# A change to a kernel

A Trainium2 kernel in raw Bass. Each change is traced through the code before it is run; then its result is given, and at the end why.

## The inputs

From the reference program:

~~~python
kernel_name = 'mk_flamingo_gated_d1_seqx_r4_2a2c68'
~~~

The reference program's inputs, by name, type and shape:

~~~text
x: float32 [4, 1024, 256]
ctx_1024: float32 [4, 77, 256]
g_xattn: float32 [1]
g_ffn: float32 [1]
L0_xattn_W_q: float32 [256, 256]
L0_xattn_b_q: float32 [256]
L0_xattn_W_k: float32 [256, 256]
L0_xattn_b_k: float32 [256]
L0_xattn_W_v: float32 [256, 256]
L0_xattn_b_v: float32 [256]
L0_xattn_W_o: float32 [256, 256]
L0_xattn_b_o: float32 [256]
L0_ffn_ln_g: float32 [256]
L0_ffn_ln_b: float32 [256]
L0_ffn_Wr: float32 [256, 7]
L0_ffn_W1: float32 [7, 256, 1024]
L0_ffn_W3: float32 [7, 256, 1024]
L0_ffn_W2: float32 [7, 1024, 256]
L0_ffn_W1s: float32 [256, 1024]
L0_ffn_W3s: float32 [256, 1024]
L0_ffn_W2s: float32 [1024, 256]
~~~

## The kernel

This version passes the check below. Parts that the changes do not touch are left out, as marked.

~~~python
from contextlib import ExitStack
import concourse.bass as bass
import concourse.mybir as mybir
F32 = mybir.dt.float32
F32R = mybir.dt.float32r
I32 = mybir.dt.int32
U32 = mybir.dt.uint32
ALU = mybir.AluOpType
ACT = mybir.ActivationFunctionType
AX = mybir.AxisListType
P = 128
B, S, D = 4, 1024, 256
SK = 77
H, DH = 16, 16
FF = 1024
E = 7
# ... lines 17 to 19 left out
N = 512
TT = N // P
NB = T // N
# ... lines 23 to 29 stand in the diff
NTT = T // P
NSL = E * NR
WCOLS = KD * FF
PIECE = 512
NPIECE = 3 * WCOLS // PIECE
RING = 4
# ... lines 36 to 39 left out
OHB = 4
# ... lines 41 to 48 left out
    def at(self, n):
        return isinstance(self.n, int) and self.n == n
# ... lines 51 to 74 left out
    for half in range(2):
# ... lines 76 to 89 left out
def period(do, b):
    n, f = b.next(), b.prev()
    def nxt(step, *args):
        do(step, n, *args)
# ... lines 94 to 97 left out
    nxt("keys")
    do("scores", b, 0)
    do("scores", b, 1)
    if b.at(1):
        do("logits", f)
# ... lines 103 to 111 stand in the diff
    nxt("stack")
    do("norm2", b)
    down(0)
    down(1)
    nxt("maxima", 0)
# ... lines 117 to 124 left out
    nxt("maxima", 1)
    up(6)
    nxt("maxima", 2)
# ... lines 128 to 192 left out
    def do(step, *args):
        if step in steps:
            steps[step](*args)
# ... lines 196 to 202 left out
    last_period(do, end)
def with_experts(eng, expert):
    with eng.Fori(0, E // 2) as i:
# ... lines 206 to 215 stand in the diff
    return min(max(m, 0) * each, 2 * NTT), min(max(m + 1, 0) * each, 2 * NTT)
def max_banks(b, t):
    if b.at(0):
# ... lines 219 to 230 left out
        self.eng, self.sem, self.base, self.k = eng, sem, base, 0
# ... lines 232 to 236 left out
def build(nc, a, out):
# ... lines 238 to 240 left out
    def sb(name, shape, dt=F32):
        return ctx.enter_context(nc.sbuf_tensor(name, shape, dt))
    KB = 256
    AR = sb("split_operands", [P, 142 * KB], F32R)
    def ar(off_kb, *dims):
        n = 1
        for d in dims:
            n *= d
        v = AR[:, off_kb * KB:off_kb * KB + n]
        names = "abcd"[:len(dims)]
        if len(dims) == 1:
            return v
        return v.rearrange(f"p ({' '.join(names)}) -> p {' '.join(names)}", **dict(zip(names, dims)))
    W0 = ar(0, 2, 3, WCOLS)
    W1_ = ar(48, 2, 3, WCOLS)
    wat = ar(48, 2, 4, KD, D)
    xT = ar(64, 2, KD, N)
    qT = ar(72, 2, KD, N)
    qst = ar(80, NPAIR, N)
    kst = ar(96, NPAIR, 2, SK)
    kbd = ar(101, KD, 8, SK)
    hTs = [ar(130, 2, KD, N), ar(106, 2, KD, N)]
    gT = ar(114, 2, RING, N)
    ctx_s = ar(114, 2, KD, B * SK)
# ... lines 265 to 271 stand in the diff
        for d in dims:
            n *= d
        v = AF[:, off_kb * KB:off_kb * KB + n]
        names = "abcd"[:len(dims)]
        if len(dims) == 1:
# ... lines 277 to 284 stand in the diff
    att = zb.rearrange("p a b -> p (a b)").rearrange("p (k n) -> p k n", k=KD)
    sil = [af(40, N), af(42, N)]
    xn = af(44, TT, D)
    gf = sb("hidden", [P, 2, N])
    stage = [af(0, WCOLS), af(8, WCOLS)]
    xg = af(16, NR, D)
    ye = af(22, NR, D)
    rc = sb("recip_den", [P, N])
    hf = rc
    watt_stage = af(8, 4, 2 * D)
    sh_stage = [af(32, WCOLS // 2), af(40, WCOLS // 2), gf.rearrange("p a n -> p (a n)")]
    ctx_f = af(36, KD, B, SK)
    ident = sb("ident", [P, P])
    mones = sb("ones", [P, P])
    lower = sb("earlier_tokens", [P, P])
# ... lines 300 to 306 stand in the diff
    lnb = sb("ln_bias", [P, KD])
    wrf = sb("router_raw", [P, KD, E])
    gx = sb("gate_x", [P, 1])
    gy = sb("gate_f", [P, 1])
    tgx = sb("tanh_gate_x", [P, 1])
    tgf = sb("tanh_gate_f", [P, 1])
    passed = sb("all_set", [P, 1])
    nhalf = sb("minus_half", [P, TT])
    stt = [sb(f"bn_parts{j}", [P, TT, 6]) for j in range(2)]
    mv = [sb(f"mean_var{j}", [P, TT, 2]) for j in range(2)]
    vs = [sb(f"var_scaled{j}", [P, TT]) for j in range(2)]
    rstd = [sb(f"rstd{j}", [P, TT]) for j in range(2)]
    mx = sb("row_max", [P, TT, H])
    tabg = sb("gather_table", [P, NSL], I32)
    tabs = sb("scatter_table", [P, NSL], I32)
    tabw = sb("gate_table", [P, NSL])
    gidx = sb("gather_now", [P, NR], I32)
    sidx = [sb("scatter_now0", [P, NR], I32), sb("scatter_now1", [P, NR], I32)]
    gw = [sb("gates_now0", [P, NR]), sb("gates_now1", [P, NR])]
    bank = [ctx.enter_context(nc.psum_tensor(f"bank{j}", [P, 512], F32)) for j in range(8)]
    kscr = nc.dram_tensor("k_scratch", (2, D, B * SK), F32).ap()
    zscr = nc.dram_tensor("z_scratch", (T, D), F32).ap()
    at = {}
# ... lines 330 to 334 left out
        at[region_kb] = off + n
# ... lines 336 to 340 left out
    r_lg, r_tmp, r_em8 = (rt(16, NTT, E) for _ in range(3))
    r_oh = rt(16, 2, NTT, E)
    r_tot, r_inc = (rt(16, 2 * NTT, E) for _ in range(2))
# ... lines 344 to 346 left out
    r_iota = rt(24, P)
    r_steps = rt(24, NR)
# ... lines 349 to 355 stand in the diff
    scores_ready exp_done pv_done recip_done attn_done ah_ready al_ready oproj_ready x1_ready mv2_ready rstd2_pre rstd2_ready
    z_ready z_stored zT_ready hh_ready hf_ready hl_ready lg_ready lgs_ready lgT_ready lg_done
    a_ready b_ready sil_done gmul_done gh_ready gl_ready acc_ready acc_done out_stored0 out_stored1
# ... lines 359 to 361 left out
    sig = {n: sem(n) for n in names}
    stage_loaded = [sig["stage_loaded0"], sig["stage_loaded1"]]
    shared_loaded = [sig[f"shared_loaded{j}"] for j in range(3)]
    x_loaded = [sig["x_loaded0"], sig["x_loaded1"]]
# ... lines 366 to 375 left out
           a["L0_ffn_W3s"].rearrange("(k p) f -> p k f", p=P),
           a["L0_ffn_W2s"].rearrange("(k p) d -> p k d", p=P)]
# ... lines 378 to 384 stand in the diff
    def apart(eng):
        eng.sem_inc(sig["passed"], 1)
    block = ctx.enter_context(nc.Block())
    @block.sync
    def _(sp):
        sp.sem_inc(out_stored[1], 16)
        for k in range(KD):
            sp.dma_start(ctx_f[:, k], a["ctxT"].rearrange("b (k p) t -> k p b t", p=P)[k]).then_inc(sig["ctx_loaded"], 16)
# ... lines 393 to 398 stand in the diff
            n_const += 1
            sp.dma_start(dst, src, allow_slow_non_contiguous=small).then_inc(sig["consts_loaded"], 16)
        load_attention(1, sig["wk_loaded"])
        sp.dma_start(xb[0], x_rows[0]).then_inc(x_loaded[0], 16)
        sp.dma_start(bk[:, :], a["L0_xattn_b_k"].rearrange("(k p) -> p k", p=P), allow_slow_non_contiguous=True)\
          .then_inc(sig["bk_loaded"], 16)
        load_attention(0, sig["wq_loaded"])
        const(bq[:, :], a["L0_xattn_b_q"].rearrange("(k p) -> p k", p=P), small=True)
        const(tbo[:, :], a["L0_xattn_b_o"].partition_broadcast(P))
        const(gx[:, :], a["g_xattn"].partition_broadcast(P))
        const(gy[:, :], a["g_ffn"].partition_broadcast(P))
        sp.dma_start(xb[1], x_rows[1]).then_inc(x_loaded[1], 16)
        const(bvb[:, :], a["L0_xattn_b_v"].partition_broadcast(SK))
        const(wrf[:, :, :], a["L0_ffn_Wr"].rearrange("(k p) e -> p k e", p=P))
# ... lines 413 to 420 stand in the diff
                sp.dma_start(kscr[j].rearrange("(k p) t -> p k t", p=P), k_s[:, j].bitcast(F32)).then_inc(sig["k_stored"], 16)
        def load_shared(h):
            if h >= 3:
                sp.wait_ge(sig["wsplit_lo"], NSTEP0 + 2 * (h - 2))
            m, part = h // 2, h % 2
            kk = wsv[m].shape[1] // 2
            sp.dma_start(sh_stage[h % 3].rearrange("p (k f) -> p k f", k=kk), wsv[m][:, part * kk:(part + 1) * kk])\
# ... lines 428 to 430 left out
        def load_more_shared(b, half):
            if b.at(0) and half == 0:
                for h in range(3, 6):
                    load_shared(h)
        def load_keys(b):
            if b.c == 0:
                bt = b.i
                sp.wait_ge(sig["zeros_ready"], 1)
                sp.wait_ge(sig["m_done"], b.n * TT)
                kd = kscr.rearrange("s (g j d) (b t) -> s j d g b t", g=KD, j=8, b=B)
                for j in range(8):
                    src = k_s[16 * j:16 * j + 16, 0, :, 0:SK].bitcast(F32) if b.at(0) else kd[0, j, :, :, bt, :]
                    sp.dma_start(kbd[16 * j:16 * j + 16, :, j, :].bitcast(F32), src).then_inc(sig["kbd_loaded"], 16)
                sp.wait_ge(sig["k_stored"], 32)
                sp.wait_ge(sig["scores_ready"], b.n * NPAIR)
# ... lines 446 to 450 left out
        def stack_queries(b):
            sp.wait_ge(sig["qh_ready"], (b.n + 1) * KD)
            if b.at(1):
                sp.wait_ge(sig["scores_ready"], NPAIR)
            for r in range(4):
                for base in (0, 64):
                    sp.dma_start(qst[base:base + 32, r::4, :].bitcast(F32), q_of(b)[32 * r:32 * r + 32, 0].bitcast(F32)).then_inc(sig["qst_loaded"], 16)
            sp.wait_ge(sig["ql_ready"], (b.n + 1) * KD)
            for r in range(4):
                sp.dma_start(qst[32:64, r::4, :].bitcast(F32), q_of(b)[32 * r:32 * r + 32, 1].bitcast(F32)).then_inc(sig["qst_loaded"], 16)
        def stack_maxima(b):
            sp.wait_ge(sig["mtr_ready"], b.n + 1)
            for r0, r1, loaded in ((0, 2, sig["qst_loaded"]), (2, NPAIR, sig["qst_rest_loaded"])):
                sp.dma_start(qst[96:112, r0:r1, :].bitcast(F32),
                             mtr[:, :].bitcast(F32).unsqueeze(1).broadcast_to([H, r1 - r0, N])).then_inc(loaded, 16)
        def store_z(b):
            sp.wait_ge(sig["z_ready"], (b.n + 1) * TT)
            sp.dma_start(z_rows[b.n], zb).then_inc(sig["z_stored"], 16)
            if not (b.at(NB - 2) or b.at(NB - 1)):
                sp.dma_start(xb[b.c], x_rows[b.n + 2]).then_inc(x_loaded[b.c], 16)
        def store_out(b):
            if b.at(NB - 1):
                return
            sp.wait_ge(sig["acc_done"], (b.n + 1) * TT)
            sp.dma_start(out_rows[b.n], x1[b.c]).then_inc(out_stored[b.c], 16)
        def load_weights(e):
            for j in range(3):
                sp.wait_ge(sig["wsplit_lo"], (e.n * 3 + 3 + j) * NSTEP0)
                buf, _ = matrix(e, j)
                sp.dma_start(stage[buf].rearrange("p (k f) -> p k f", k=wv[j].shape[2]), wv[j][e.n])\
                  .then_inc(stage_loaded[buf], 16)
# ... lines 482 to 492 left out
        for c in range(2):
            sp.wait_ge(out_stored[c], 16 * NB // 2 + 16 * c)
        sp.wait_ge(sig["scattered"], 16 * NR * E)
    @block.gpsimd
    def _(pool):
        st = Steps(pool, sig["pool_const"], 0)
        def do(ins):
            st.did(ins)
            st.wait()
        pool.sem_inc(sig["ye_free"], 1)
        do(pool.memset(ident[:, :], 0.0))
        pool.affine_select(out=ident[:, :], in_=ident[:, :], compare_op=ALU.not_equal, fill=1.0, base=0,
                           pattern=[[-1, P]], channel_multiplier=1).then_inc(sig["ident_ready"], 1)
# ... lines 506 to 508 left out
        do(pool.affine_select(out=kneg, in_=kneg.bitcast(F32), compare_op=ALU.not_equal, fill=-1.0, base=0,
                              pattern=[[-1, H], [0, SK]], channel_multiplier=1))
        pool.memset(passed[:, :], 0.0).then_inc(sig["zeros_ready"], 1)
        do(pool.memset(nhalf[:, :], -0.5))
        do(pool.memset(mones[:, :], 1.0))
# ... lines 514 to 522 stand in the diff
            pool.wait_ge(sig["mv_ready"], b.n + 1)
            apart(pool)
            pool.tensor_scalar(vs[0][:, :], mv[0][:, :, 1], EPS, None, ALU.add).then_inc(sig["rstd_pre"], 1)
# ... lines 526 to 529 left out
            for t in range(TT):
                pool.tensor_tensor(xb[b.c][:, t], xb[b.c][:, t], tbo[:, :], ALU.add).then_inc(sig["xb_ready"], 1)
# ... lines 532 to 537 left out
        def attention_lo(b, half):
            if half == 0:
# ... lines 540 to 542 left out
            for k in range(KD):
                pool.wait_ge(sig["ah_ready"], b.n * KD + k + 1)
                aT = q_of(b)
                pool.tensor_tensor(aT[:, 1, k], att[:, k], aT[:, 0, k].bitcast(F32), ALU.subtract)\
                    .then_inc(sig["al_ready"], 1)
        def stationary_values(b):
            if b.c == 0:
# ... lines 550 to 561 stand in the diff
            apart(pool)
            pool.tensor_scalar(vs[1][:, :], mv[1][:, :, 1], 1.0 + EPS, EPS * EPS, ALU.mult, ALU.add)\
                .then_inc(sig["rstd2_pre"], 1)
            pool.wait_ge(sig["rstd2_pre"], b.n + 1)
            pool.tensor_tensor(rstd[1][:, :], vs[1][:, :], nhalf[:, :], ALU.pow).then_inc(sig["rstd2_ready"], 1)
        def route_const(ch):
            if ch > 0:
                return
            pool.wait_ge(sig["lg_done"], NB)
            pool.wait_ge(sig["z_stored"], 16 * NB)
            pool.iota(r_em8, pattern=[[0, NTT], [1, E]], base=-8, channel_multiplier=0,
# ... lines 573 to 586 left out
        def onehot_values():
# ... lines 588 to 590 left out
            for n in range(0, 2 * NTT, OHV):
# ... lines 592 to 596 left out
                pool.tensor_tensor(v[:, :, 1], v[:, :, 1], wide(gall[:, n:n + OHV]), ALU.mult).then_inc(sig["oh_val"], 1)
# ... lines 598 to 610 left out
        def expert(e):
# ... lines 612 to 614 left out
            for half in range(2):
                pool.wait_ge(sig["acc_done"], T // P + (e.n * 2 + half + 1) * (NR // 2))
# ... lines 617 to 625 left out
    def _(act):
        def split_attention(j):
            act.copy(wat[:, 0, j], watt_stage[:, j]).then_inc(sig["wsplit_hi"], 1)
        def project_keys():
            act.wait_ge(sig["ctx_loaded"], 16 * KD)
            act.copy(ctx_s[:, 0], ctx_f.rearrange("p k b t -> p k (b t)")).then_inc(sig["ctx_hi"], 1)
            act.wait_ge(sig["wk_loaded"], 16)
            split_attention(1)
            act.wait_ge(sig["wq_loaded"], 16)
            split_attention(0)
            act.wait_ge(sig["bk_loaded"], 16)
            for k in range(KD):
                act.wait_ge(sig["kps_ready"], k + 1)
                act.activation(k_s[:, 0, k], bank[k][:, 0:B * SK], ACT.Identity, bias=bk[:, k:k + 1])\
                   .then_inc(sig["k_hi"], 1)
            act.wait_ge(sig["consts_loaded"], 16 * NCONST)
# ... lines 642 to 650 stand in the diff
            for j in range(2):
                m, col = h // 2, (h % 2 * 2 + j) * PIECE
                act.copy(W0[:, 0, m, col:col + PIECE], sh_stage[h % 3][:, j * PIECE:(j + 1) * PIECE])\
                   .then_inc(sig["wsplit_hi"], 1)
        def transpose_x(b):
            for k in range(KD):
                act.wait_ge(sig["xT_ready"], b.n * KD + k + 1)
                act.copy(xT[:, 0, k], bank[6 + k][:, :]).then_inc(sig["xh_ready"], 1)
# ... lines 659 to 663 left out
        def maxima_T(b):
            act.wait_ge(sig["mT_ready"], b.n + 1)
            if b.at(1):
                act.wait_ge(sig["qst_loaded"], 16 * NQST)
                act.wait_ge(sig["qst_rest_loaded"], 16)
# ... lines 669 to 678 stand in the diff
                exps(b, p)
        def scores(b, half):
            for p in range(2 + 2 * half, 4 + 4 * half):
                exps(b, p)
                if b.at(0):
# ... lines 684 to 690 stand in the diff
            act.copy(q_of(b)[:, 0, 1], att[:, 1]).then_inc(sig["ah_ready"], 1)
        def transpose_z(b):
            for k in range(KD):
                act.wait_ge(sig["zT_ready"], b.n * KD + k + 1)
                act.activation(hTs[b.c][:, 0, k], bank[z_bank(b) + k][:, :], ACT.Identity, bias=lnb[:, k:k + 1],
# ... lines 696 to 702 stand in the diff
        def up(b, f):
            if f >= 1:
                hidden_hi(b, f - 1)
# ... lines 706 to 711 left out
        def split_piece(e, n):
            m, j = n // 4, n % 4
            buf, loaded = matrix(e, m)
            if j == 0:
                act.wait_ge(stage_loaded[buf], loaded)
            dst = (W1_ if e.c == 0 else W0)[:, 0, m, j * PIECE:(j + 1) * PIECE]
            act.copy(dst, stage[buf][:, j * PIECE:(j + 1) * PIECE]).then_inc(sig["wsplit_hi"], 1)
        def xe_hi(e, g):
            k, half = g % KD, g // KD
            ps = bank[XE_BANK[g] if e.at(0) else 7]
            act.wait_ge(sig["xeT_ready"], e.n * 4 + g + 1)
            act.activation(xe[e.c][:, 0, k, half * HALF:(half + 1) * HALF], ps[:, 0:HALF], ACT.Identity,
                           bias=lnb[:, k:k + 1], scale=lng[:, k:k + 1]).then_inc(sig["xe_hi"], 1)
# ... lines 725 to 729 left out
        def count():
            act.wait_ge(sig["r_onehots"], 1)
            act.activation(r_e2, r_d, ACT.Exp).then_inc(sig["rexp_done"], 1)
# ... lines 733 to 736 left out
        def store_last(b):
            if b.at(NB - 1):
                act.wait_ge(sig["acc_done"], NB * TT)
# ... lines 740 to 749 left out
        def expert(e):
            base = NB * NF + e.n * 2 * NF
            for n in range(2 * NF + 1):
                if n >= 1:
                    act.wait_ge(sig["gmul_done"], base + n)
                    act.copy(gT[:, 0, (n - 1) % RING, 0:HALF], gf[:, (n - 1) % 2, 0:HALF]).then_inc(sig["gh_ready"], 1)
# ... lines 756 to 765 left out
    def _(dve):
        def split_attention(n, j):
            dve.wait_ge(sig["wsplit_hi"], n + 1)
            dve.tensor_tensor(wat[:, 1, j], watt_stage[:, j], wat[:, 0, j].bitcast(F32), ALU.subtract)\
               .then_inc(sig["wsplit_lo"], 1)
# ... lines 771 to 776 left out
        def keys_lo():
# ... lines 778 to 783 left out
            dve.tensor_scalar(tbo[:, :], tbo[:, :], tgx[:, 0:1], None, ALU.mult).then_inc(sig["tbo_ready"], 1)
# ... lines 785 to 794 left out
        def norm_stats(st, which, src, ready):
# ... lines 796 to 799 left out
            for t in range(TT):
                last = dve.bn_aggr(mv[which][:, t], stt[which][:, t])
                if t < TT - 1:
                    st.did(last)
            last.then_inc(ready, 1)
        def norm(b):
# ... lines 806 to 813 left out
            for t in range(TT):
                dve.tensor_scalar(xn[:, t], xb[b.c][:, t], mv[0][:, t, 0:1], rstd[0][:, t:t + 1], ALU.subtract, ALU.mult)\
# ... lines 816 to 827 left out
        def maxima(b, t):
            dve.wait_ge(sig["m_ready"], b.n * TT + t + 1)
            for j, (h0, h1) in enumerate(MAX_HEADS):
                last = dve.tensor_reduce(mx[:, t, h0:h1],
                                         bank[max_banks(b, t)[j]][:, 0:(h1 - h0) * SK].rearrange("p (h t) -> p h t", t=SK), AX.X, ALU.max)
# ... lines 833 to 847 stand in the diff
            dve.wait_ge(out_stored[b.c], b.i * 16 + 16 * b.c)
            for t in range(TT):
                dve.wait_ge(sig["oproj_ready"], b.n * TT + t + 1)
                dve.scalar_tensor_tensor(out=x1[b.c][:, t], in0=bank[project_bank(b, t)][:, 0:D], scalar=tgx[:, 0:1],
                                         in1=xb[b.c][:, t], op0=ALU.mult, op1=ALU.add).then_inc(sig["x1_ready"], 1)
# ... lines 853 to 856 left out
        def norm2(b):
# ... lines 858 to 860 left out
            for t in range(TT):
                dve.tensor_scalar(zb[:, t], x1[b.c][:, t], mv[1][:, t, 0:1], rstd[1][:, t:t + 1], ALU.subtract, ALU.mult)\
                   .then_inc(sig["z_ready"], 1)
        def transpose_z(b):
            for k in range(KD):
                dve.wait_ge(sig["hl_ready"], b.n * KD + k)
                dve.wait_ge(sig["hh_ready"], b.n * KD + k + 1)
                dve.tensor_scalar(hf[:, :], bank[z_bank(b) + k][:, :], lng[:, k:k + 1], lnb[:, k:k + 1], ALU.mult, ALU.add)\
                   .then_inc(sig["hf_ready"], 1)
                dve.wait_ge(sig["hf_ready"], b.n * KD + k + 1)
                dve.tensor_tensor(hTs[b.c][:, 1, k], hf[:, :], hTs[b.c][:, 0, k].bitcast(F32), ALU.subtract)\
                   .then_inc(sig["hl_ready"], 1)
# ... lines 873 to 879 stand in the diff
               .then_inc(sig["gl_ready"], 1)
        def up(b, f):
# ... lines 882 to 887 left out
            dve.tensor_tensor(gf[:, f % 2], bank[(2 * f + 1) % 3][:, :], sil[f % 2], ALU.mult)\
# ... lines 889 to 891 left out
        def shared_out(b):
            for t in range(TT):
                dve.wait_ge(sig["acc_ready"], b.n * TT + t // 2 * 2 + 2)
                dve.scalar_tensor_tensor(out=x1[b.c][:, t], in0=bank[6 + t // 2][:, t % 2 * D:t % 2 * D + D],
                                         scalar=tgf[:, 0:1], in1=x1[b.c][:, t], op0=ALU.mult, op1=ALU.add)\
                   .then_inc(sig["acc_done"], 1)
        rst = Steps(dve, sig["route_step"], 0)
        def do(ins):
            rst.did(ins)
            rst.wait()
        def choose(ch):
            fl = lambda v: v.rearrange("p t e -> p (t e)")
            bc = lambda v: v.unsqueeze(2).broadcast_to([P, NTT, E])
            if ch == 0:
                dve.wait_ge(sig["lg_done"], NB)
# ... lines 907 to 940 left out
        def slots():
# ... lines 942 to 949 left out
            last = dve.scalar_tensor_tensor(out=r_lo, in0=r_ge, scalar=1e6, in1=r_lo, op0=ALU.mult, op1=ALU.add)
            last.then_inc(sig["slots_ready"], 1)
# ... lines 952 to 974 left out
        def xe_lo(e, g):
            k, half = g % KD, g // KD
# ... lines 977 to 996 left out
        def split_piece(e, n):
            m, j = n // 4, n % 4
            buf, _ = matrix(e, m)
# ... lines 1000 to 1004 left out
        def y_out(e, half):
# ... lines 1006 to 1008 left out
            for t in range(NR // 2):
                dve.wait_ge(sig["acc_ready"], T // P + (e.n * 2 + half) * (NR // 2) + t + 1)
                r = half * (NR // 2) + t
                dve.tensor_scalar(ye[0:RT, r, :], bank[4 + t][0:RT, 0:D], gw[e.c][0:RT, r:r + 1], None, ALU.mult)\
                   .then_inc(sig["acc_done"], 1)
        def expert(e):
            base = NB * NF + e.n * 2 * NF
            dve.wait_ge(sig["acc_done"], T // P + e.n * NR)
# ... lines 1017 to 1020 left out
            for n in range(2 * NF + 1):
# ... lines 1022 to 1026 left out
                if n < 2 * NF:
# ... lines 1028 to 1030 left out
                    dve.tensor_tensor(gf[:, n % 2, 0:HALF], bank[2 * (n % 2) + 1][:, 0:HALF], sil[n % 2][:, 0:HALF],
                                      ALU.mult).then_inc(sig["gmul_done"], 1)
# ... lines 1033 to 1041 left out
    def _(pe):
        def three(o, lhs, rhs, first, last):
            pe.matmul(o, lhs[0], rhs[0], start=first, stop=False)
            pe.matmul(o, lhs[0], rhs[1], start=False, stop=False)
            return pe.matmul(o, lhs[1], rhs[0], start=False, stop=last)
        def project_keys():
            pe.wait_ge(sig["ctx_lo"], 1)
            pe.wait_ge(sig["wsplit_lo"], 1)
            for m in range(KD):
                for k in range(KD):
                    last = three(bank[m][:, 0:B * SK], [wat[:, j, 1, k, m * P:(m + 1) * P] for j in range(2)],
                                 [ctx_s[:, j, k] for j in range(2)], k == 0, k == KD - 1)
                last.then_inc(sig["kps_ready"], 1)
        def project_values():
            pe.wait_ge(sig["wsplit_lo"], NSTEP0 - 1)
            for b in range(B):
                if b >= 2:
                    pe.wait_ge(sig["v_ready"], b - 1)
                for k in range(KD):
                    last = three(bank[2 + b % 2][0:SK, 0:D], [ctx_s[:, j, k, b * SK:(b + 1) * SK] for j in range(2)],
                                 [wat[:, j, 2, k] for j in range(2)], k == 0, k == KD - 1)
                last.then_inc(sig["vps_ready"], 1)
# ... lines 1064 to 1071 stand in the diff
                        pe.wait_ge(sig["xn_ready"], b.n * TT + t + 1)
                    mm = pe.transpose(bank[6 + k][:, t * P:(t + 1) * P], xn[:, t, k * P:(k + 1) * P], ident[:, :])
                mm.then_inc(sig["xT_ready"], 1)
        def queries(b):
# ... lines 1076 to 1078 left out
            elif b.at(1):
# ... lines 1080 to 1082 left out
            for m in range(KD):
                for k in range(KD):
                    mm = three(bank[4 + m][:, :], [wat[:, j, 0, k, m * P:(m + 1) * P] for j in range(2)],
                               [xT[:, j, k] for j in range(2)], k == 0, k == KD - 1)
                mm.then_inc(sig["q_ready"], 1)
        def maxima(b, t):
            if b.at(0):
# ... lines 1090 to 1094 left out
                elif t >= 2:
                    pe.wait_ge(sig["m_done"], t - 1)
            elif b.at(1):
                pe.wait_ge(sig["m_done"], TT + max(t - 1, 0))
                if t == 0:
                    pe.wait_ge(sig["ql_ready"], 2 * KD)
            else:
                pe.wait_ge(sig["m_done"], b.n * TT + t)
                if t == 0:
                    pe.wait_ge(sig["x1_ready"], b.n * TT)
                    pe.wait_ge(sig["ql_ready"], (b.n + 1) * KD)
                    if b.c == 0:
                        pe.wait_ge(sig["kbd_loaded"], (b.i + 1) * 128)
                if t == 1:
                    pe.wait_ge(sig["lg_done"], b.n)
            for j, (h0, h1) in enumerate(MAX_HEADS):
                for k in range(KD):
                    g0, g1 = max(h0, 8 * k), min(h1, 8 * k + 8)
                    if g0 < g1:
                        mm = pe.matmul(bank[max_banks(b, t)[j]][:, (g0 - h0) * SK:(g1 - h0) * SK], q_of(b)[:, 0, k, t * P:(t + 1) * P],
                                       kbd[:, k, g0 - 8 * k:g1 - 8 * k, :], start=True, stop=True)
            mm.then_inc(sig["m_ready"], 1)
        def maxima_T(b):
            pe.wait_ge(sig["m_done"], (b.n + 1) * TT)
            for t in range(TT):
# ... lines 1120 to 1139 stand in the diff
            mm.then_inc(sig["scores_ready"], 1)
        def first_scores(b):
            pe.wait_ge(sig["qst_loaded"], (b.n + 1) * 16 * NQST)
# ... lines 1143 to 1147 left out
            else:
                pe.wait_ge(sig["gmul_done"], (b.n - 1) * NF)
            for p in range(2):
# ... lines 1151 to 1164 stand in the diff
                banks = 2 if b.at(0) else 3
                if t >= banks:
                    pe.wait_ge(sig["x1_ready"], b.n * TT + t - banks + 1)
                for k in range(KD):
                    mm = three(bank[project_bank(b, t)][:, 0:D], [q_of(b)[:, j, k, t * P:(t + 1) * P] for j in range(2)],
                               [wat[:, j, 3, k] for j in range(2)], k == 0, k == KD - 1)
                mm.then_inc(sig["oproj_ready"], 1)
        def transpose_z(b):
            if b.at(0):
                pe.wait_ge(sig["m_done"], 2 * TT)
            elif not b.at(NB - 1):
                pe.wait_ge(sig["m_done"], (b.n + 1) * TT + 1)
            for k in range(KD):
                for t in range(TT):
                    if k == 0:
                        pe.wait_ge(sig["z_ready"], b.n * TT + t + 1)
                    mm = pe.transpose(bank[z_bank(b) + k][:, t * P:(t + 1) * P], zb[:, t, k * P:(k + 1) * P], ident[:, :])
                mm.then_inc(sig["zT_ready"], 1)
        def logits(b):
            if b.at(0):
                pe.wait_ge(sig["wr_ready"], 1)
# ... lines 1186 to 1199 stand in the diff
                pe.wait_ge(sig["wsplit_lo"], 4 * NSTEP0)
            for w, ready in ((0, sig["a_ready"]), (1, sig["b_ready"])):
# ... lines 1202 to 1205 left out
                for k in range(KD):
                    mm = three(bank[(2 * f + w) % 3][:, :],
                               [W0[:, j, w, k * FF + f * P:k * FF + (f + 1) * P] for j in range(2)],
                               [hTs[b.c][:, j, k] for j in range(2)], k == 0, k == KD - 1)
                mm.then_inc(ready, 1)
        def down(b, f):
            pe.wait_ge(sig["gl_ready"], b.n * NF + f + 1)
            for t in range(TT):
                o = bank[6 + t // 2][:, t % 2 * D:t % 2 * D + D]
                lhs = [gT[:, j, f % RING, t * P:(t + 1) * P] for j in range(2)]
                rhs = [W0[:, j, 2, f * D:(f + 1) * D] for j in range(2)]
                pe.matmul(o, lhs[0], rhs[0], start=(f == 0 and t % 2 == 0), stop=False, skip_group_check=True)
                pe.matmul(o, lhs[0], rhs[1], start=False, stop=False, skip_group_check=True)
                mm = pe.matmul(o, lhs[1], rhs[0], start=False, stop=(f == NF - 1), skip_group_check=True)
                if f == NF - 1:
                    mm.then_inc(sig["acc_ready"], 1)
        def count():
            pe.wait_ge(sig["r_onehots"], 1)
            oh = r_oh.rearrange("p c t e -> p (c t e)")
            pe.matmul(bank[3][:, 0:2 * NTT * E], lower[:, :], oh, start=True, stop=True).then_inc(sig["r_counts"], 1)
            pe.matmul(bank[4][:, 0:2 * NTT * E], mones[:, :], oh, start=True, stop=True).then_inc(sig["r_counts"], 1)
        def place(k, part):
            for n in range(*placed(k, part)):
                pe.wait_ge(sig["oh_row"], n + 1)
                pe.wait_ge(sig["oh_val"], 2 * (n // OHV + 1))
                mm = pe.matmul(bank[5][0:RT, 0:2 * NSL], r_row[:, n % OHB],
                               r_val[n // OHV % 2][:, n % OHV].rearrange("p a b -> p (a b)"),
                               start=(n == 0), stop=(n == 2 * NTT - 1))
                mm.then_inc(sig["oh_used"], 1)
        def xpose(e, g):
            k, half = g % KD, g // KD
# ... lines 1237 to 1240 left out
            for t in range(NR // 2):
                mm = pe.transpose(ps[:, t * RT:(t + 1) * RT], xg[0:RT, half * (NR // 2) + t, k * P:(k + 1) * P],
                                  ident[0:RT, 0:RT])
            mm.then_inc(sig["xeT_ready"], 1)
# ... lines 1245 to 1252 left out
        def expert(e):
            base = NB * NF + e.n * 2 * NF
            w = W1_ if e.c == 0 else W0
            def down(n):
                half, f = n // NF, n % NF
                pe.wait_ge(sig["gl_ready"], base + n + 1)
                if f == 0:
                    pe.wait_ge(sig["acc_done"], T // P + (e.n * 2 + half) * (NR // 2))
                for t in range(NR // 2):
                    mm = three(bank[4 + t][0:RT, 0:D], [gT[:, j, n % RING, t * RT:(t + 1) * RT] for j in range(2)],
                               [w[:, j, 2, f * D:(f + 1) * D] for j in range(2)], f == 0, f == NF - 1)
                    if f == NF - 1:
                        mm.then_inc(sig["acc_ready"], 1)
# ... lines 1266 to 1269 left out
            for n in range(2 * NF):
                half, f = n // NF, n % NF
# ... lines 1272 to 1275 left out
                for m, ready in ((0, sig["a_ready"]), (1, sig["b_ready"])):
                    for k in range(KD):
                        mm = three(bank[2 * (n % 2) + m][:, 0:HALF],
# ... lines 1279 to 1281 left out
                    mm.then_inc(ready, 1)
# ... lines 1283 to 1300 left out
    for name, src in [*INS.items(), *((n, n) for n in SAME)]:
# ... lines 1302 to 1311 left out
~~~

## The check

Each version is built for the chip and then run in the instruction-level simulator with its race detector on. The run must end, and the outputs must be finite and agree with the reference within bounds. A version can fail by a data race, a semaphore race, a deadlock, NaN or inf, wrong values, a read of memory that it has not written, or a refusal by the build. The simulator fills memory that was never written with NaN and refuses most reads of bytes that still belong to an earlier tile.

## Change 1, to the kernel above

~~~diff
--- before.py
+++ after.py
@@ -23,7 +23,8 @@
 KD = D // P
 NF = FF // P
 NPAIR = H // 2
-NG = H // 4
+NG = 2
+SLOT = 2 * DH
 RT = 122
 NR = CAP // RT
 HALF = CAP // 2
@@ -103,9 +104,9 @@
     up(0)
     if b.at(1):
         do("logits_T", f)
-    nxt("transpose_x")
     do("attention_hi", b)
     up(1)
+    nxt("transpose_x")
     up(2)
     do("project", b)
     nxt("queries")
@@ -206,10 +207,13 @@
         expert(Turn(i, 0))
         expert(Turn(i, 1))
     expert(Turn(E // 2, 0))
-def val_at(par, j):
-    return DH * j + 64 * par
-def den_at(par, j):
-    return DH * j + 64 * (1 - par)
+def column_tile(p, w):
+    return SLOT * (p % 2 * 2 + w)
+def place_in_tile(p):
+    return p % 4 // 2
+def feature_at(h):
+    p, w = h // 2, h % 2
+    return h // 8 * P + column_tile(p, w) + place_in_tile(p) * DH
 def placed(k, part):
     each = -(-2 * NTT // (2 * (TABLE_AT - 2)))
     m = 2 * (k - 3) + part
@@ -265,7 +269,7 @@
     k_s = ar(119, 2, KD, B * SK)
     xe = [ar(130, 2, KD, CAP), ar(96, 2, KD, CAP)]
     wrs = sb("router_split", [P, KD, 2 * E], F32R)
-    mtr = sb("row_max_T", [H, N], F32R)
+    mtr = ar(138, N)[0:H]
     AF = sb("float_data", [P, 48 * KB], F32)
     def af(off_kb, *dims):
         n = 1
@@ -277,8 +281,9 @@
             return v
         return v.rearrange(f"p ({' '.join(names)}) -> p {' '.join(names)}", **dict(zip(names, dims)))
     xb = [af(0, TT, D), af(4, TT, D)]
-    prob = [af(8, 2, N), af(12, 2, N)]
-    vst = af(16, 2, 2, 4, P)
+    prob = [af(8, 2, N), af(12, 2, N), af(20, 2, N), sb("probabilities", [P, 2, N])]
+    vst = af(16, H, SLOT)
+    dst = af(18, 2, SLOT)
     vall = af(24, B, D)
     x1 = [af(28, TT, D), af(32, TT, D)]
     zb = af(36, TT, D)
@@ -300,7 +305,7 @@
     lgall = sb("logit_parts", [P, NTT, 2 * E])
     lgs = sb("logits_T", [2 * E, N])
     tbo = sb("gated_bias_o", [P, D])
-    bvb = sb("bias_v", [SK, D])
+    bvb = af(39, D)[0:SK]
     bq = sb("bias_q", [P, KD])
     bk = sb("bias_k", [P, KD])
     lng = sb("ln_gain", [P, KD])
@@ -349,7 +354,7 @@
     r_row = rc[:, 0:OHB * RT].rearrange("p (a b) -> p a b", a=OHB)
     r_val = [rt(36, OHV, 2, NSL), rt(44, OHV, 2, NSL)]
     assert at[16] <= 8 * KB and at[24] <= 4 * KB and at[36] <= 4 * KB
-    names = """passed consts_loaded bk_loaded ctx_loaded wk_loaded wq_loaded stage_loaded0 stage_loaded1 shared_loaded0 shared_loaded1 shared_loaded2 x_loaded0 x_loaded1 ident_ready zeros_ready ones_ready pool_const
+    names = """passed consts_loaded bk_loaded ctx_loaded wk_loaded wq_loaded wo_loaded stage_loaded0 stage_loaded1 shared_loaded0 shared_loaded1 shared_loaded2 x_loaded0 x_loaded1 ident_ready zeros_ready ones_ready pool_const
     tanh_done wsplit_hi wsplit_lo tbo_ready ctx_hi ctx_lo wr_hi wr_ready kps_ready k_hi k_lo k_stored vps_ready v_ready
     mv_ready rstd_pre rstd_ready xn_ready xb_ready xT_ready xh_ready xl_ready q_ready qh_ready ql_ready
     qst_loaded qst_rest_loaded kst_loaded kbd_loaded vst_ready m_ready m_done mT_ready mtr_ready
@@ -378,7 +383,7 @@
     def matrix(e, m):
         buf = (e.c + m) % 2
         order = [(0, 0), (0, 2), (1, 1)] if buf == 0 else [(0, 1), (1, 0), (1, 2)]
-        before = 32 if buf == 0 else 0
+        before = 16 if buf == 0 else 0
         return buf, (e.i * 3 + order.index((e.c, m)) + 1) * 16 + before
     def q_of(b):
         return hTs[0] if b.at(0) else qT
@@ -393,6 +398,11 @@
         def load_attention(j, loaded):
             sp.dma_start(watt_stage[:, j], a[("WqT", "WkT", "WvT", "WoT")[j]].rearrange("(k p) d -> p k d", p=P))\
               .then_inc(loaded, 16)
+        def load_output_weights(loaded):
+            for h in range(H):
+                k, row = feature_at(h) // P, feature_at(h) % P
+                sp.dma_start(watt_stage[row:row + DH, 3, k * D:(k + 1) * D], a["WoT"][h * DH:(h + 1) * DH, :])\
+                  .then_inc(loaded, 16)
         n_const = 0
         def const(dst, src, small=False):
             nonlocal n_const
@@ -413,8 +423,8 @@
         const(lng[:, :], a["L0_ffn_ln_g"].rearrange("(k p) -> p k", p=P), small=True)
         const(lnb[:, :], a["L0_ffn_ln_b"].rearrange("(k p) -> p k", p=P), small=True)
         assert n_const == NCONST
-        for j in (2, 3):
-            load_attention(j, stage_loaded[0])
+        load_attention(2, stage_loaded[0])
+        load_output_weights(sig["wo_loaded"])
         def project_keys():
             sp.wait_ge(sig["k_lo"], KD)
             for j in range(2):
@@ -514,9 +524,9 @@
         do(pool.affine_select(out=lower[:, :], in_=mones[:, :], compare_op=ALU.is_gt, fill=0.0, base=0,
                               pattern=[[1, P]], channel_multiplier=-1))
         do(pool.memset(vst[0:SK], 0.0))
-        for par in range(2):
-            for j in range(4):
-                do(pool.memset(vst[0:SK, :, par, j, den_at(par, j):den_at(par, j) + DH], 1.0))
+        do(pool.memset(dst[0:SK], 0.0))
+        for s in range(2):
+            do(pool.memset(dst[0:SK, s, s * DH:(s + 1) * DH], 1.0))
         pool.memset(passed[:, :], 0.0).then_inc(sig["ones_ready"], 1)
         def norm(b):
             pool.wait_ge(sig["rstd_ready"], b.n)
@@ -550,12 +560,12 @@
                 if b.at(0):
                     pool.wait_ge(sig["v_ready"], B)
                 pool.wait_ge(sig["pv_done"], b.n * NPAIR)
-                for par in range(2):
-                    for j in range(4):
-                        src = vall[0:SK, b.i, :].rearrange("t (g w j d) -> t g w j d", g=2, w=2, j=4)[:, :, par, j, :]
-                        pool.tensor_copy(vst[0:SK, :, par, j, val_at(par, j):val_at(par, j) + DH], src)\
+                heads = vst[0:SK].rearrange("t (g s h) c -> t g s h c", g=2, s=2)
+                values = vall[0:SK, b.i, :].rearrange("t (g s h d) -> t g s h d", g=2, s=2, h=4)
+                for s in range(2):
+                    for g in range(2):
+                        pool.tensor_copy(heads[:, g, s, :, s * DH:(s + 1) * DH], values[:, g, s])\
                             .then_inc(sig["vst_ready"], 1)
-                        pool.wait_ge(sig["vst_ready"], b.i * 8 + par * 4 + j + 1)
         def norm2(b):
             pool.wait_ge(sig["rstd2_ready"], b.n)
             pool.wait_ge(sig["mv2_ready"], b.n + 1)
@@ -642,9 +652,10 @@
             act.activation(tgx[:, :], gx[:, :], ACT.Tanh).then_inc(sig["tanh_done"], 1)
             act.activation(tgf[:, :], gy[:, :], ACT.Tanh).then_inc(sig["tanh_done"], 1)
         def project_values():
-            act.wait_ge(stage_loaded[0], 32)
-            for j in (2, 3):
-                split_attention(j)
+            act.wait_ge(stage_loaded[0], 16)
+            split_attention(2)
+            act.wait_ge(sig["wo_loaded"], 16 * H)
+            split_attention(3)
             act.copy(wrs[:, :, 0:E], wrf[:, :, :]).then_inc(sig["wr_hi"], 1)
         def split_shared(h):
             act.wait_ge(shared_loaded[h % 3], 16 * (h // 3 + 1))
@@ -669,10 +680,10 @@
             act.copy(mtr[:, :], bank[maxT_bank(b)][0:H, :]).then_inc(sig["mtr_ready"], 1)
         def exps(b, p):
             act.wait_ge(sig["scores_ready"], b.n * NPAIR + p + 1)
-            if p >= 2:
-                act.wait_ge(sig["pv_done"], b.n * NPAIR + p - 1)
+            if p >= 4:
+                act.wait_ge(sig["pv_done"], b.n * NPAIR + (p - 4) // 2 * 2 + 2)
             for w in range(2):
-                last = act.activation(prob[p % 2][0:SK, w], bank[2 * (p % 2) + w][0:SK, :], ACT.Exp, scale=DH ** -0.5)
+                last = act.activation(prob[p % 4][0:SK, w], bank[2 * (p % 2) + w][0:SK, :], ACT.Exp, scale=DH ** -0.5)
             last.then_inc(sig["exp_done"], 1)
         def first_scores(b):
             for p in range(2):
@@ -684,7 +695,7 @@
                     split_shared(p - 2)
             if half == 0:
                 return
-            act.wait_ge(sig["attn_done"], b.n * NG + 2)
+            act.wait_ge(sig["attn_done"], b.n * NG + 1)
             act.copy(q_of(b)[:, 0, 0], att[:, 0]).then_inc(sig["ah_ready"], 1)
         def attention_hi(b):
             act.wait_ge(sig["attn_done"], (b.n + 1) * NG)
@@ -696,7 +707,7 @@
                                scale=lng[:, k:k + 1]).then_inc(sig["hh_ready"], 1)
         def logits(b):
             act.wait_ge(sig["lg_ready"], b.n + 1)
-            act.copy(lgs[:, :], bank[6 if b.at(0) else 5][0:2 * E, :]).then_inc(sig["lgs_ready"], 1)
+            act.copy(lgs[:, :], bank[3 if b.at(0) else 5][0:2 * E, :]).then_inc(sig["lgs_ready"], 1)
         def hidden_hi(b, f):
             act.wait_ge(sig["gmul_done"], b.n * NF + f + 1)
             act.copy(gT[:, 0, f % RING], gf[:, f % 2]).then_inc(sig["gh_ready"], 1)
@@ -833,15 +844,12 @@
             last.then_inc(sig["m_done"], 1)
         def scores(b, half):
             dve.wait_ge(sig["z_stored"], b.n * 16)
-            for g in range(2 * half, 2 * half + 2):
-                dve.wait_ge(sig["pv_done"], b.n * NPAIR + 2 * g + 2)
-                dve.wait_ge(sig["hl_ready"], b.n * KD)
-                dve.wait_ge(sig["attn_done"], b.n * NG + g)
-                va, dn = (slice(0, 64), slice(64, 128)) if g % 2 == 0 else (slice(64, 128), slice(0, 64))
-                dve.reciprocal(rc[va, :], bank[4 + g % 2][dn, :]).then_inc(sig["recip_done"], 1)
-                dve.wait_ge(sig["recip_done"], b.n * NG + g + 1)
-                dve.tensor_tensor(att[va, g // 2], bank[4 + g % 2][va, :], rc[va, :], ALU.mult)\
-                   .then_inc(sig["attn_done"], 1)
+            dve.wait_ge(sig["pv_done"], b.n * NPAIR + 4 * half + 4)
+            dve.wait_ge(sig["hl_ready"], b.n * KD)
+            dve.wait_ge(sig["attn_done"], b.n * NG + half)
+            dve.reciprocal(rc[:, :], bank[5 + 2 * half][:, :]).then_inc(sig["recip_done"], 1)
+            dve.wait_ge(sig["recip_done"], b.n * NG + half + 1)
+            dve.tensor_tensor(att[:, half], bank[4 + 2 * half][:, :], rc[:, :], ALU.mult).then_inc(sig["attn_done"], 1)
         def project(b):
             st = Steps(dve, sig["dve_s2"], b.n * 7)
             dve.wait_ge(sig["xb_ready"], (b.n + 1) * TT)
@@ -873,7 +881,7 @@
         def logits_T(b):
             dve.wait_ge(sig["lgT_ready"], b.n + 1)
             dve.tensor_copy(lgall[:, bass.ds(b.n * TT, TT), :],
-                            bank[7 if b.at(0) else 3][:, 0:64].rearrange("p (t e) -> p t e", t=TT)[:, :, 0:2 * E]).then_inc(sig["lg_done"], 1)
+                            bank[3][:, 0:64].rearrange("p (t e) -> p t e", t=TT)[:, :, 0:2 * E]).then_inc(sig["lg_done"], 1)
         def hidden_lo(b, f):
             dve.wait_ge(sig["gh_ready"], b.n * NF + f + 1)
             dve.tensor_tensor(gT[:, 1, f % RING], gf[:, f % 2], gT[:, 0, f % RING].bitcast(F32), ALU.subtract)\
@@ -1064,8 +1072,8 @@
         def transpose_x(b):
             if b.at(0):
                 pe.wait_ge(sig["ident_ready"], 1)
-            if b.at(2):
-                pe.wait_ge(sig["lg_done"], 1)
+            if not (b.at(0) or b.at(1)):
+                pe.wait_ge(sig["attn_done"], b.n * NG)
             for k in range(KD):
                 for t in range(TT):
                     if k == 0:
@@ -1120,20 +1128,27 @@
                 mm = pe.transpose(bank[maxT_bank(b)][0:H, t * P:(t + 1) * P], mx[:, t], ident[:, :])
             mm.then_inc(sig["mT_ready"], 1)
         def pv(b, p):
+            half = p // 4
             if p == 0:
                 if b.at(0):
                     pe.wait_ge(sig["ones_ready"], 1)
                     pe.wait_ge(sig["ql_ready"], 2 * KD)
-                pe.wait_ge(sig["vst_ready"], (b.i + 1) * 8)
-            if p % 2 == 0 and p >= 4:
-                pe.wait_ge(sig["attn_done"], b.n * NG + p // 2 - 1)
-            pe.wait_ge(sig["exp_done"], b.n * NPAIR + p + 1)
-            for w in range(2):
-                h = 2 * p + w
-                g, j = h // 4, h % 4
-                mm = pe.matmul(bank[4 + g % 2][:, :], vst[0:SK, g // 2, g % 2, j, :], prob[p % 2][0:SK, w],
-                               start=(j == 0), stop=(j == 3))
-            mm.then_inc(sig["pv_done"], 1)
+                pe.wait_ge(sig["vst_ready"], (b.i + 1) * 4)
+            if p == 4:
+                if b.at(1):
+                    pe.wait_ge(sig["hl_ready"], KD)
+                elif not b.at(0):
+                    pe.wait_ge(sig["acc_done"], (b.n - 1) * TT)
+            pe.wait_ge(sig["exp_done"], b.n * NPAIR + p + 2)
+            s = place_in_tile(p)
+            for values in (True, False):
+                for q in (p, p + 1):
+                    for w in range(2):
+                        at = column_tile(q, w)
+                        mm = pe.matmul(bank[4 + 2 * half + (0 if values else 1)][at:at + SLOT, :],
+                                       vst[0:SK, 2 * q + w, :] if values else dst[0:SK, s, :], prob[q % 4][0:SK, w],
+                                       start=(s == 0), stop=(s == 1))
+            mm.then_inc(sig["pv_done"], 2)
         def pair_scores(b, p):
             for w in range(2):
                 mm = pe.matmul(bank[2 * (p % 2) + w][0:SK, :], kst[0:112, p, w, :], qst[0:112, p, :], start=True, stop=True)
@@ -1151,14 +1166,19 @@
                 pair_scores(b, p)
         def scores(b, half):
             if half == 0:
-                pv(b, 0)
                 pe.wait_ge(sig["qst_rest_loaded"], (b.n + 1) * 16)
-            for p in range(2 + 2 * half, 4 + 4 * half):
-                pe.wait_ge(sig["exp_done"], b.n * NPAIR + p - 1)
-                pair_scores(b, p)
-                pv(b, p - 1)
-            if half == 1:
-                pv(b, NPAIR - 1)
+            for p in range(2 + 4 * half, 4 + 4 * half, 2):
+                for q in (p, p + 1):
+                    pe.wait_ge(sig["exp_done"], b.n * NPAIR + q - 1)
+                    pair_scores(b, q)
+                pv(b, p - 2)
+            if half == 0:
+                for q in (4, 5):
+                    pe.wait_ge(sig["exp_done"], b.n * NPAIR + q - 1)
+                    pair_scores(b, q)
+                pv(b, 2)
+            else:
+                pv(b, NPAIR - 2)
         def project(b):
             pe.wait_ge(sig["al_ready"], (b.n + 1) * KD)
             for t in range(TT):
@@ -1186,14 +1206,14 @@
             pe.wait_ge(sig["hl_ready"], (b.n + 1) * KD)
             for k in range(KD):
                 for j in range(2):
-                    mm = pe.matmul(bank[6 if b.at(0) else 5][0:2 * E, :], wrs[:, k, :], hTs[b.c][:, j, k], start=(k + j == 0),
+                    mm = pe.matmul(bank[3 if b.at(0) else 5][0:2 * E, :], wrs[:, k, :], hTs[b.c][:, j, k], start=(k + j == 0),
                                    stop=(k + j == 2))
             mm.then_inc(sig["lg_ready"], 1)
         def logits_T(b):
             pe.wait_ge(sig["lgs_ready"], b.n + 1)
             apart(pe)
             for t in range(TT):
-                mm = pe.transpose(bank[7 if b.at(0) else 3][:, 16 * t:16 * t + 2 * E], lgs[:, t * P:(t + 1) * P], ident[0:2 * E, 0:2 * E])
+                mm = pe.transpose(bank[3][:, 16 * t:16 * t + 2 * E], lgs[:, t * P:(t + 1) * P], ident[0:2 * E, 0:2 * E])
             mm.then_inc(sig["lgT_ready"], 1)
         def up(b, f):
             if b.at(0) and f == 0:
~~~

### Trace

1. The diff, hunk by hunk.
 - `NG` goes from 4 to 2, and `SLOT` = 32 is new.
 - In `period`, `transpose_x` moves behind `attention_hi` and `up(1)`.
 - `column_tile`, `place_in_tile` and `feature_at` replace `val_at` and `den_at`.
 - `mtr` moves to `ar(138)` and `bvb` to `af(39)`.
 - `prob` becomes four buffers, `vst` shrinks, and `dst` is new.
 - `wo_loaded` is new, the `before` constant becomes 16, and WoT is loaded by 16 DMAs.
 - Pool memsets and value copies change, so `vst_ready` counts 4 per batch.
 - The ACT `exps` waits and the `attn_done` count change. The DVE does one reciprocal and one multiply per half.
 - The block 0 logits move from banks 6 and 7 to bank 3.
 - The PE `transpose_x` wait changes from `lg_done` to `attn_done`.
 - `pv` uses banks 4/5 and 6/7 in column tiles, and the `scores` loop is regrouped.

2. Arenas. `vst` is 16*32 = 512 words (16..18), `dst` is 64 words from 18, `prob[2]` is 20..24 and `vall` starts at 24. These are disjoint. `bvb` is 39..40. `ctx_f` holds 616 words from 36 and ends before 38.5. `att`/`zb` cover 36..40, but `att` is first written after `pv`, which needs `vst_ready`, which needs `v_ready` at B, so the values (and the bias in them) are finished. `mtr` is 138..140, just above `hTs[0]` (130..138). `xe[0]` reaches over it only after the last `qst_rest_loaded` has been awaited. Closed.

3. Space. The new buffer adds 4096 bytes, while `mtr` (2048) and `bvb` (1024) leave. Named allocations: AR and AF 194560, hidden 4096, `rc` 2048, three squares 1536, `lgall` 1792, `lgs` 2048, `tbo` 1024, `prob[3]` 4096, and the small ones about 1436. The sum is about 212636 against 212992 (208 KiB). It fits by some 356 bytes if nothing is padded; the rounding is not shown, so a small risk stays.

4. Head layout. Head h has p = h//2. For h = 0..3, p = 0,1, s = 0 and tiles start at 0, 32, 64, 96. For h = 4..7, s = 1 on the same tiles. The Pool view `(g s h)` gives head g*8+s*4+h and writes columns s*16..s*16+16, while the other 16 columns stay zero. `dst[:, s]` has ones in those same columns. After both s, each bank row holds its own value and denominator, and no row is unwritten. `feature_at(5)` = 32+16 = 48, and WoT rows 80..96 go to partitions 48..64, which matches. Closed.

5. Accumulation flags. Is four open groups in one bank legal? Each covers one 32-partition quadrant, and the Trainium skill's PSUM page says `first_mm` clears bits per bank and quadrant, so the groups are independent. Outputs start at 0/32/64/96, which are legal column tiles. Stationary and moving operands both have 77 partitions from 0. Closed.

6. Counts in the attention loop. PE: pairs 2, 3 wait `exp_done` 1, 2; `pv(0)` waits 2 and sets `pv_done` to 2. Pairs 4, 5 wait 3, 4; `pv(2)` waits 4 and sets 4. Half 1: pairs 6, 7 wait 5, 6; `pv(4)` waits 6, `pv(6)` waits 8. ACT: `exps` 4, 5 wait `pv_done` 2; 6, 7 wait 4. Every target is met by an earlier instruction, so there is no cycle. `prob[p % 4]` is rewritten only after its `pv`; for p < 4 of the next block, `scores_ready` follows the previous `pv` on the PE, whose matmuls finish in order. DVE half 0 waits 4, half 1 waits 8. Closed.

7. WoT load. `wo_loaded` waits 16*16 = 256 with all 16 DMAs counted, so only the full count releases it. `stage_loaded[0]` now gets one early increment, and `before` = 16 agrees. Closed.

8. Banks 6 and 7 under `pv`, half 1. For block 0, `pv(0,0)` waits `ql_ready` 2*KD, so `queries(1)` and therefore `transpose_x(1)` are finished. For block 1, `hl_ready` KD covers the z transposes. For block 2, `acc_done` 1*TT covers block 0's accumulator. `transpose_x(n)` waits `attn_done` n*2, after both halves are read. `down` follows `gl_ready`, which the DVE raises after its `scores`. Closed on the printed lines.

9. Block 0's logits in bank 3. In period 1 they follow `scores(1,1)`, whose last `pv(1,6)` waits for all eight exps, so `exps(1,7)` has left bank 3. ACT copies bank 3 to `lgs`; PE `logits_T(0)` waits `lgs_ready`, then writes bank 3. The DVE reads it in `logits_T` and raises `lg_done`.

10. Who writes bank 3 next, and does it wait for `lg_done` 1? PE order then is `up(1)`, `transpose_x(2)`, `up(2)`, `project(1)`. `up` uses `(2 * f + w) % 3`, banks 0 to 2. `transpose_x(2)` holds banks 6 and 7. `project(1)` has `banks = 2 if b.at(0) else 3`, and tiles 0, 1, 2 have no wait between them. `project_bank` is left out; banks 0 to 2 hold live `up` results and 6 and 7 the x transposes, so the three banks left are 3, 4 and 5.

11. Does anything order that write behind the DVE read? `project(1)` waits `al_ready` 4. That comes from Pool after `ah_ready`, from ACT after `attn_done` 4. The DVE raised `attn_done` in `scores(1,1)`, before `logits_T(0)`. `transpose_x(2)` also waits only `attn_done` 4 and `xn_ready`; no norm step stands between `scores` and `transpose_x` in the printed period, so `xn_ready` appears older than the read.

12. Could `up(2)` supply the order? Its bank 1 was last used by `up(0)`, whose `gmul` precedes `logits_T(0)` on the DVE. Its bank 2 needs only the ACT result of `up(1)`. The wait lines are left out, but a minimal wait of `gmul_done` 1 would not cover the read. The removed line `pe.wait_ge(sig["lg_done"], 1)` used to stand on the PE before `project(1)`; the first printed one left is in `maxima(2, 1)`, after `project(1)`.

13. Later blocks: for b >= 1 logits use banks 5 and 3 late in the period, and `maxima(n, 1)` waits `lg_done`. Only block 0's parts are exposed.

14. Weighing. Layout, counts and the half loop close. The open fault is the DVE read of bank 3 in `logits_T(0)` against the PE write of `project(1)`: same bank, same quadrants, no printed semaphore between them after the removal. It rests on an inferred bank map and on unseen `up` waits, so it is likely, not certain. Space is the lesser risk. The forecast is a data race on PSUM bank 3.

Verdict before the run: it fails with a data race (chance of passing: 42 in 100).

### Result

The version was refused by the build.

~~~text
AssertionError: ran out of SBUF while allocating tensor gate_table (dt.float32[128, 42]); need 168B, have 120B (base=229224, top=229344)
  line 1329, in kernel: build(nc, aps, out)
  line 327, in build: tabw = sb("gate_table", [P, NSL])
  line 246, in sb: return ctx.enter_context(nc.sbuf_tensor(name, shape, dt))
~~~

## Trying a fix

The build stops at `gate_table`: `NSL` is 42, so it needs 168 bytes per partition, and 120 are left between base 229224 and top 229344. `NR` is 6, so `gidx`, the two `sidx` and the two `gw` need another 5 * 24 = 120 bytes. By size alone, before any rounding, the overrun is 168 + 120 - 120 = 168 bytes. The change set it off by allocating `probabilities`, 4096 bytes, while removing only `row_max_T` and `bias_v`, 3072 bytes together. Step 3 of the trace judged that this would fit. By size alone, a repair has to free at least 168 bytes, plus whatever rounding takes. `mx` takes 4 * 16 * 4 = 256 and serves only the attention periods. `dst` ends at 18.25 KB of `AF` and `prob[2]` starts at 20, so `mx` can lie at 19. The old `vst` covered that place for a longer life than `mx` needs.

~~~diff
--- before.py
+++ after.py
@@ -322,5 +322,5 @@
     vs = [sb(f"var_scaled{j}", [P, TT]) for j in range(2)]
     rstd = [sb(f"rstd{j}", [P, TT]) for j in range(2)]
-    mx = sb("row_max", [P, TT, H])
+    mx = af(19, TT, H)
     tabg = sb("gather_table", [P, NSL], I32)
     tabs = sb("scatter_table", [P, NSL], I32)
~~~

Freeing 256 bytes covers the 168 counted by size and leaves at most 88, before any rounding. `mx` ends at 19.25 KB, clear of `dst` and `prob[2]`; routing reuses the region only after `lg_done` reaches `NB`, behind the last transpose of `mx`. The build should now finish allocating. The larger risk is the fault that the refusal may have hidden: `logits_T(0)` reading bank 3 against `project(1)`, likely unordered because `project_bank` and the waits of `up` are left out. Chance of passing: 45 in 100.

The patched version failed with a data race.

~~~text
PsumBankConflict: PSUM bank conflict (core 0): DVE READ(bank7) and the earlier PE WRITE(bank7) both use PSUM bank 7, partitions 0-31, and nothing orders them: the earlier instruction is PE instruction #152 and engine DVE is only synchronized with PE instructions through #144. Two engines may not access one 2048-byte PSUM bank within the same 32-partition quadrant at the same time, reads included and whether or not their bytes overlap (here partitions 0-127 on PE and 0-127 on DVE): the bank is one single-ported RAM per partition and the hardware does not arbitrate. On trn2 the NEFF runs to completion and NRT reports TRAINIUM_NC_ERROR_TYPE_PSUM_COLLISION (NRT_EXEC_COMPLETED_WITH_ERR, code 1004), a colliding read can return corrupted data and a colliding Activation or DVE write is mostly dropped; measured for every pairing of a PE write, an Activation read or write and a DVE read or write in one block, clean across quadrants and across banks. Order the two with a semaphore wait, or put them on different banks. (neuron-cc's scheduler fences such pairs, in a pass concourse does not run; T
~~~

### A second try, on top of the first

The first try is confirmed: allocation now completes, and a fault that the refusal hid shows. The message has a DVE read of bank 7 beside PE write #152, with the DVE synchronized only through #144. Half 1 of the change reads bank 7 in `dve.reciprocal`, after `pv_done` 8. The PE write spans partitions 0-127, so it is no 32-row `pv` tile, and `project(0)` waits behind `attn_done` through `al_ready`. Eight matmuls past `pv(0, 6)` fit `maxima(1, 0)` and `maxima(1, 1)`, likely four each; they wait only `m_done` and `ql_ready`. The change moved half 1 from banks 4 and 5 without a guard for this write. A wait for both halves at the end of PE `scores(0, 1)` protects every later write. The removed `lg_done` wait is the same slip for bank 3.

~~~diff
--- before.py
+++ after.py
@@ -1075,4 +1075,6 @@
             if not (b.at(0) or b.at(1)):
                 pe.wait_ge(sig["attn_done"], b.n * NG)
+            if b.at(2):
+                pe.wait_ge(sig["lg_done"], 1)
             for k in range(KD):
                 for t in range(TT):
@@ -1180,4 +1182,6 @@
             else:
                 pv(b, NPAIR - 2)
+                if b.at(0):
+                    pe.wait_ge(sig["attn_done"], NG)
         def project(b):
             pe.wait_ge(sig["al_ready"], (b.n + 1) * KD)
~~~

`attn_done` reaches 2 after the DVE has read banks 4 to 7, and needs only `pv` work already issued, so the first wait orders the reads without a cycle. The `lg_done` wait stands behind `logits_T(0)` on the PE and before `project(1)`, so it is also reachable. No count or space changes. The remaining risk is a further bank or arena conflict in left-out lines, such as `z_bank` and `project_bank` against the new banks 6 and 7. Chance of passing: 72 in 100.

The patched version passed the check.

The patched version passed the check; it was not run on a chip. It cures the space and bank 7 faults, with more order than needed: `transpose_x(2)` and `up(2)` now wait for the bank 3 read, which neither touches. "protects every later write" holds only for block 0's reads. The writer was a guess at left-out lines; a wait in `maxima` at block 1 would also fit. No run tested the `lg_done` hunk alone.

## Why change 1 failed

The build fits all SBUF tensors below one limit, so a net growth has to stay within the spare bytes. This change grows by 1024 B. The kernel before it had at most 856 B spare, its only protection.

The second rule is PSUM's, by bank and 32-partition quadrant: the next engine's access needs a semaphore behind the last reader, whatever bytes either touches. Before the change, `pv` and the DVE reads of its results stayed out of banks 6 and 7, so later PE work there needed no wait on those reads.

On a chip. The build refuses this version, so no program exists and nothing reaches a chip.

The trace in hindsight. Step 3 went wrong. Its sum, 212636 B, recounts correctly, but it was set against 208 KiB with "It fits by some 356 bytes if nothing is padded", and step 14 ranked space "the lesser risk".

Two things were assumed: that the top is exactly 224 KiB (it is 32 B lower) and that no bytes go to a start offset or to rounding. The tensors before `gate_table` sum to 212348 B. Beyond a 16384 B scratch, `base` is 492 B higher than that, and the cause is not shown. 17 of those tensors are only 4 to 56 B long, so a margin of 356 B called for the space verdict.

Step 8 also went wrong when it closed banks 6 and 7. It followed the writers before `pv`, `transpose_x(n)` and `down`, but not the other PE writes after `scores(0, 1)`. The first patched run found one on bank 7 with no order behind the DVE. Which step issued it is likely `maxima` of block 1, since `max_banks` is not printed in full.

The race of steps 9 to 12 on bank 3 was never reported: the first patched run stopped at bank 7, and the patched version has the `lg_done` wait back. That it existed is likely, not certain, since `project_bank` is not printed.

To carry over. When a change to raw Bass buffers adds net bytes per partition and the printed tensors come within a few hundred bytes of the limit, treat the build's space check as the first failure: a start offset and rounding over many tiny tensors can use up such a margin. When it also moves a reader to new PSUM banks, list every later access by another engine to the same banks and quadrants, and find what orders each behind the reader.
